# A change to a kernel

A Trainium2 kernel in raw Bass. Each change is traced through the code before it is run; then its result is given, and at the end why.

## The inputs

From the reference program:

~~~python
kernel_name = 'mk_dlrm_tower_d1_rec_r8_75a49c'
~~~

The reference program's inputs, by name, type and shape:

~~~text
dense_ctx: float32 [1024, 16]
ids: int32 [1024, 26]
tbl_0: float32 [12500, 32]
tbl_1: float32 [1250, 32]
tbl_2: float32 [1250, 32]
tbl_3: float32 [125000, 32]
tbl_4: float32 [1000, 32]
tbl_5: float32 [125000, 32]
tbl_6: float32 [125000, 32]
tbl_7: float32 [1000, 32]
tbl_8: float32 [12500, 32]
tbl_9: float32 [1000, 32]
tbl_10: float32 [1000, 32]
tbl_11: float32 [125000, 32]
tbl_12: float32 [12500, 32]
tbl_13: float32 [12500, 32]
tbl_14: float32 [1000, 32]
tbl_15: float32 [125000, 32]
tbl_16: float32 [125000, 32]
tbl_17: float32 [1000, 32]
tbl_18: float32 [1000, 32]
tbl_19: float32 [1250, 32]
tbl_20: float32 [125000, 32]
tbl_21: float32 [1000, 32]
tbl_22: float32 [12500, 32]
tbl_23: float32 [1000, 32]
tbl_24: float32 [12500, 32]
tbl_25: float32 [1000, 32]
W_top1: float32 [272, 512]
b_top1: float32 [512]
W_top2: float32 [512, 256]
b_top2: float32 [256]
W_top3: float32 [256, 1]
L0_rec_W1: float32 [128, 26, 26]
L0_rec_b1: float32 [128]
L0_rec_W2: float32 [128, 128, 26]
L0_rec_b2: float32 [128]
~~~

## The kernel

This version passes the check below. Parts that the changes do not touch are left out, as marked.

~~~python
from contextlib import ExitStack
import concourse.bass as bass
from concourse import mybir
F32 = mybir.dt.float32
I32 = mybir.dt.int32
BF16 = mybir.dt.bfloat16
ALU = mybir.AluOpType
ACT = mybir.ActivationFunctionType
AXIS = mybir.AxisListType
def build_tower(nc, dense, ids, tables, w_top1, b_top1, w_top2, b_top2, w_top3, w1, b1, w2, b2, out, gram_rows):
    B, DC = dense.shape
    NF = len(tables)
    K = tables[0].shape[1]
    H = w1.shape[0]
    N1, N2 = w_top1.shape[1], w_top2.shape[1]
    P = 128
    Q = P // K
    BT = P // Q
    UB = BT // 2
    TILES = B // P
    C1, C2 = N1 // P, N2 // P
    GA, GT = 8, 10
    T0 = 2 * GA
    assert NF == 2 * GA + GT and K == 32 and H == P
    RUNS = [(17, 2, 1), (21, 3, 2)]
    PICKED = [f + step * i for f, n, step in RUNS for i in range(n)]
    NX, CH, PARTS = len(PICKED), 8, 3
    XP = tables[PICKED[0]].shape[0] // CH
    assert all(tables[f].shape[0] == XP * CH for f in PICKED) and XP <= P
    GATHERED_T = [f for f in range(T0, NF) if f not in PICKED]
    DG = 5
    DR = DG * DC
    def n_pairs(n):
        return n * (n + 1) // 2
    R_AA, R_UU = 0, n_pairs(GA)
    R_TT = 2 * n_pairs(GA)
    R_ONE = R_TT + n_pairs(GT)
    R1 = R_ONE + 1
    assert R1 == P
    N_AU = GA * GA
    R2 = N_AU + T0
    RS = R1 + R2
    L1, L2 = 1 + NF, GT + 1
    QS = NF + 2
    X_T = R1
    X_AU = X_T + T0 * GT
    RW = X_AU + N_AU
    NC2 = GT // 2
    NV = NF + NC2
    G0 = 7 * T0
    G1 = N_AU + 3 * T0
    assert RW <= 512 and 2 * N_AU == P and (GT - 7) * T0 == G1 - N_AU
    WA, WT = GA // 2 - 1, GT // 2 - 1
    S_U = GA + WA
    S_T = 2 * S_U
    SLOTS = S_T + GT + WT
    UNITS = 4
    with ExitStack() as ctx:
        def sb(name, shape, dt=F32):
            return ctx.enter_context(nc.sbuf_tensor(name, shape, dt))
        def ps(name):
            return ctx.enter_context(nc.psum_tensor(name, [P, 512], F32))
        def sem(name):
            return ctx.enter_context(nc.semaphore(name))
# ... lines 65 to 67 left out
        m1 = early[:, 0:L1 * P]
        m2 = early[:, L1 * P:(L1 + NC2) * P]
        ms = early[:, (L1 + NC2) * P:(L1 + NC2 + GT) * P]
        pairs = sb("pairs", [P, UNITS, UB, RS])
        odd = pairs[:, UNITS // 2:].rearrange("p u b r -> p (u b r)")
        ids_first = odd[0:XP, 0:2 * NX * P]
        hot_first = odd[0:XP, 2 * NX * P:2 * NX * P + NX * CH * P // 2].bitcast(BF16)
        parts = sb("parts", [XP, PARTS, NX * CH * K])
        row_i = sb("row_i", [XP, CH], I32)
        row_f = sb("row_f", [XP, CH])
        ids_f = sb("ids_f", [P, NX, TILES])
        ids_t = sb("ids_t", [NX * TILES, P])
        block_e = sb("block_e", [P, UNITS, UB, Q, QS])
        cin = sb("cin", [P, NF * RW])[:]
        ids_rest = cin[0:XP, 0:(TILES - 2) * NX * P]
        hot_rest = cin[0:XP, (TILES - 2) * NX * P:(TILES - 2) * NX * P + NX * CH * P // 2].bitcast(BF16)
        w1_sym = sb("w1_sym", [P, RW])[:]
        gw_rows = sb("gw_rows", [P, G0 + G1])[:]
        cubic_w = sb("cubic_w", [P, NV, H])
        w2_raw = cubic_w[:].rearrange("p v h -> p (v h)")[:, 0:NF * H]
        gram_w = sb("gram_w", [P, 3, H])
        gram = sb("gram", [P, 2, P])
        rows_e = sb("rows_e", [P, 2, NF * K])
        emb_t = sb("emb_t", [P, SLOTS, BT])
        wt1 = sb("wt1", [P, 2, N1])
        wt2 = sb("wt2", [P, C1, N2])
# ... lines 94 to 101 left out
        dense_w = sb("dense_w", [DR, 2, N1], BF16)
        later = sb("later", [DR, 2])
        dense_rest = z_sb[:].rearrange("p c b -> p (c b)")
        assert TILES * DC <= P
        w_dense = acts[0:DC].rearrange("p c b -> p (c b)")[:, 0:N1]
        w_repeat = acts[0:DC].rearrange("p c b -> p (c b)")[:, N1:N1 + DR]
        w_words = [cin[0:DR, 6400 + i * N1:6400 + (i + 1) * N1] for i in range(4)]
        assert 2 * DR <= X_AU - X_T and TILES <= GT and 6400 + 4 * N1 <= NF * RW
        y_sb = sb("y_sb", [1, 2, P])
        ids_all = sb("ids_all", [P, TILES, NF], I32)
        ident = sb("ident", [P, P])
        bias1 = sb("bias1", [P, C1])
        bias2 = sb("bias2", [P, C2])
        bias_in = sb("bias_in", [P, 2])
        bias_z = sb("bias_z", [P, 1])
        ring = [ps(f"ring{i}") for i in range(4)]
        z_bank, hot_p = ps("z_bank"), ps("hot_p")
        z2_bank, z1_bank = z_bank[:, 0:P], z_bank[:, P:2 * P]
        h2_bank = ps("h2_bank")
        emb_p = ps("emb_p")
        t_p = hot_p[:, 0:GT * BT]
        def view(base, off, *dims):
            return bass.AP(base.tensor, base.offset + off, [list(base.ap[0])] + [list(d) for d in dims])
        HIGH = 1
        def upper_half(words, *dims):
            return view(words.bitcast(BF16), HIGH, *[[2 * step, n] for step, n in dims])
        upper = parts[:].rearrange("p j r -> p (j r)").bitcast(BF16)
        BIG = 1
        def upper_part(j):
            return view(upper, j * NX * CH * K * 2 + BIG, [2, NX * CH * K])
        pairs_flat = [pairs[:, u].rearrange("p b r -> p (b r)") for u in range(UNITS)]
        block_flat = [block_e[:, u].rearrange("p b q f -> p (b q f)") for u in range(UNITS)]
        emb = emb_t[:].rearrange("p s b -> p (s b)")
        ids_in, w1_in, w2_in, b_in = sem("ids_in"), sem("w1_in"), sem("w2_in"), sem("b_in")
        dense_in, w_dense_in, mlp_in = sem("dense_in"), sem("w_dense_in"), sem("mlp_in")
        raw_in, ids_out = sem("raw_in"), sem("ids_out")
# ... lines 138 to 141 left out
        ident0, ident_ready, row_ready = sem("ident0"), sem("ident_ready"), sem("row_ready")
# ... lines 143 to 146 left out
        consts, split, hot_ready, picked = sem("consts"), sem("split"), sem("hot_ready"), sem("picked")
        dense_parts, w_ready, w_left = sem("dense_parts"), sem("w_ready"), sem("w_left")
        w_repeated = sem("w_repeated")
# ... lines 150 to 152 left out
        odd_zeroed, w_copied, w_parts = sem("odd_zeroed"), sem("w_copied"), sem("w_parts")
        z_ready, h2_ready, y_ready = sem("z_ready"), sem("h2_ready"), sem("y_ready")
        F_IDS = 0
        F_SPREAD = F_IDS + 1
        F_DENSE = F_SPREAD + -(-2 * NX // 4)
        F_W2T = F_DENSE + 4
        F_GW = F_W2T + -(-NF // 4)
        F_CIN = F_GW + 1
        W_AU, W_T = X_AU + N_AU - R1, X_AU - R1
        CIN = [(f, 2, W_AU) for f in range(0, T0, 2)] + [(f, min(3, NF - f), W_T) for f in range(T0, NF, 3)]
        F_CIN_A, F_CIN_U, F_CW = F_CIN + GA // 2, F_CIN + GA, F_CIN + len(CIN)
        F_M0 = F_CW + -(-NV // 4)
        HALF = 6
        F_T1 = F_M0 + 2 * HALF
        PER_TILE = 2 * HALF + C1
        def half_fill(k, h):
            return F_M0 + h * HALF if k == 0 else F_T1 + (k - 1) * PER_TILE + h * (HALF + C1)
        def layer1_fill(k):
            return F_T1 + k * PER_TILE + (HALF if k < TILES - 1 else 0)
        def half_end(k, h):
            return half_fill(k, h) + HALF
        PLAN = [(1, 0, 4), (1, 4, 4), (2, 0, 8), (1, 8, 4), (1, 12, 4), (2, 8, 8)]
        assert len(PLAN) == HALF
        CW = [*range(T0, NF), *range(NF, NV), *range(T0)]
        EMB_AU, EMB = 5, 8
        MADE_AU, MADE_T = 5, 2
        MADE_H0, MADE = MADE_AU + MADE_T, 2 * (MADE_AU + MADE_T) + Q
        DIAG = 3 * Q
        N_INIT = Q + 1
        N_CONSTS = 1 + len(RUNS)
        N_W1, N_GW = 21, 3
        N_FOLD, N_FOLD_T, N_FOLD_CROSS = 35, 16, 17
        WARM_UP = (8, 2, 4)
        N_UNUSED, N_DENSE = 4, 6
        N_SPLIT, N_RUNS = PARTS - 1, len(RUNS)
        def rotations(n, d):
            if d == 0:
                return [(0, n, 0)]
            if 2 * d == n:
                return [(0, d, 0)]
            return [(0, n - d, 0), (n - d, d, n)]
        def batch(k):
            return slice(k * P, (k + 1) * P)
        def diagonal(source, at, u, h, q, c0, n):
            lanes = slice(q * K, (q + 1) * K)
            return (view(block_flat[u][lanes], q * QS + 1 + c0, [Q * QS, UB], [1, n]),
                    view(source[lanes], at * BT + h * UB, [1, UB], [BT, n]))
        ids_rows = gram_rows.rearrange("i l b -> (i l) b")[GT * T0:GT * T0 + NX * TILES, :]
        def spread_ids(engine, k, dst):
            src = bass.AP(ids_rows.tensor, ids_rows.offset + k * P, [[0, XP], [TILES * P, NX], [1, P]])
            engine.dma_start(dst.rearrange("p (x s) -> p x s", s=P), src).then_inc(ids_spread[k], 16)
        block = ctx.enter_context(nc.Block())
        @block.sync
        def _(sp):
            sp.dma_start(ids_all[:], ids.rearrange("(t p) f -> p t f", p=P)).then_inc(ids_in, 16)
            sp.dma_start(w_dense, w_top1[2 * P:2 * P + DC, :]).then_inc(w_dense_in, 16)
            sp.dma_start(w1_raw, w1.rearrange("h i j -> h (i j)")).then_inc(w1_in, 16)
            sp.dma_start(bias_in[:, 0:1], b1.rearrange("(h a) -> h a", a=1)).then_inc(b_in, 16)
            sp.dma_start(bias_in[:, 1:2], b2.rearrange("(h a) -> h a", a=1)).then_inc(b_in, 16)
            for x, f in enumerate(PICKED):
                sp.dma_start(parts[:, 0, x * CH * K:(x + 1) * CH * K],
                             tables[f].rearrange("(p c) k -> p (c k)", c=CH)).then_inc(raw_in, 16)
            sp.wait_ge(drained, F_IDS + 1)
            sp.dma_start(ids_rows, ids_t[:]).then_inc(ids_out, 16)
            sp.dma_start(wt1[:, 0:2, :], w_top1[0:2 * P, :].rearrange("(c p) n -> p c n", p=P)).then_inc(mlp_in, 16)
            sp.dma_start(wt2[:], w_top2.rearrange("(c p) n -> p c n", p=P)).then_inc(mlp_in, 16)
            with nc.allow_non_contiguous_dma(reason="small vectors onto the partitions"):
                sp.dma_start(wt3[:], w_top3.rearrange("(c p) a -> p (c a)", p=P)).then_inc(mlp_in, 16)
                sp.dma_start(bias1[:], b_top1.rearrange("(c p) -> p c", p=P)).then_inc(mlp_in, 16)
                sp.dma_start(bias2[:], b_top2.rearrange("(c p) -> p c", p=P)).then_inc(mlp_in, 16)
            rows = gram_rows.rearrange("i l b -> (i l) b")
            singles = rows[0:GT * T0, :].rearrange("(t s) b -> s t b", s=T0)
            def store(k):
                sp.wait_ge(y_ready, k + 1)
                sp.dma_start(out[batch(k), :].rearrange("b a -> a b"), y_sb[:, k % 2, :]).then_inc(y_out[k % 2], 16)
            sp.wait_ge(ids_out, 16)
            for k in range(TILES):
                sp.wait_ge(drained, half_end(k, 1))
                sp.dma_start(singles, ms[N_AU:R2].rearrange("p (t b) -> p t b", b=P)).then_inc(gram_out, 16)
                sp.wait_ge(gram_out, k * 16 + 16)
                sp.dma_start(gram[0:G0, 0, :], rows[0:G0, :]).then_inc(gram_in, 16)
                sp.dma_start(gram[N_AU:G1, 1, :], rows[G0:GT * T0, :]).then_inc(gram_in, 16)
                if k + 2 < TILES:
                    spread_ids(sp, k + 2, ids_rest[:, k * NX * P:(k + 1) * NX * P])
                if k:
                    store(k - 1)
            store(TILES - 1)
            for slot in range(2):
                sp.wait_ge(y_out[slot], TILES // 2 * 16)
        @block.gpsimd
        def _(pool):
            nc.gpsimd.memset(ident[:], 0.0).then_inc(ident0, 1)
            pool.wait_ge(ident0, 1)
            nc.gpsimd.affine_select(out=ident[:], in_=ident[:], pattern=[[-1, P]], compare_op=ALU.not_equal,
                                    fill=1.0, base=0, channel_multiplier=1).then_inc(ident_ready, 1)
            nc.gpsimd.iota(row_i[:], pattern=[[1, CH]], base=0, channel_multiplier=CH).then_inc(row_ready, 1)
            pool.wait_ge(ids_in, 16)
            for k in range(TILES):
                for f in [*range(T0), *GATHERED_T]:
                    if k >= 2 and f == 0:
                        pool.wait_ge(emb_ready, (k - 2) * EMB + EMB_AU)
                    if k >= 2 and f == T0:
                        pool.wait_ge(emb_ready, (k - 2) * EMB + EMB)
                    nc.gpsimd.indirect_dma_start(
                        out=rows_e[:, k % 2, f * K:(f + 1) * K], out_offset=None, in_=tables[f],
                        in_offset=bass.IndirectOffsetOnAxis(ap=ids_all[:, k, f:f + 1], axis=0),
                    ).then_inc(gathered[k % 2][0 if f < T0 else 1], 16)
        @block.vector
        def _(dve):
            def add(dst, a, b, signal):
                nc.vector.tensor_tensor(dst, a, b, ALU.add).then_inc(signal, 1)
            def copy(dst, src, signal):
                nc.vector.tensor_copy(dst, src).then_inc(signal, 1)
            def dense_rows_parts():
                words = dense_rows[:].rearrange("p t c -> p (t c)")
                left = [dense_rest[:, i * P:i * P + TILES * DC] for i in range(2)]
                at = T0 * RW + R1
                dve.wait_ge(dense_in, 16)
                nc.vector.memset(view(cin, at + 9 * DC, [RW, TILES], [1, DC]), 0.0).then_inc(dense_parts, 1)
                nc.vector.tensor_tensor(left[0], words, upper_half(words, (1, TILES * DC)),
                                        ALU.subtract).then_inc(dense_parts, 1)
                copy(view(cin, at, [RW, TILES], [3 * DC, 3], [1, DC]),
                     upper_half(words, (DC, TILES), (0, 3), (1, DC)), dense_parts)
                dve.wait_ge(dense_parts, 2)
                nc.vector.tensor_tensor(left[1], left[0], upper_half(left[0], (1, TILES * DC)),
                                        ALU.subtract).then_inc(dense_parts, 1)
                copy(view(cin, at + DC, [RW, TILES], [3 * DC, 3], [1, DC]),
                     upper_half(left[0], (DC, TILES), (0, 3), (1, DC)), dense_parts)
                dve.wait_ge(dense_parts, 4)
                copy(view(cin, at + 2 * DC, [RW, TILES], [3 * DC, 3], [1, DC]),
                     view(left[1], 0, [DC, TILES], [0, 3], [1, DC]), dense_parts)
            def dense_weights_left():
                words, first, rest, second = w_words
                dve.wait_ge(w_copied, 1)
                dve.wait_ge(w_ready, 3)
                nc.vector.scalar_tensor_tensor(first, upper_half(words, (1, N1)), later[:, 0:1], words, ALU.mult,
                                               ALU.add).then_inc(w_left, 1)
                nc.vector.tensor_tensor(rest, words, upper_half(words, (1, N1)), ALU.subtract).then_inc(w_left, 1)
                dve.wait_ge(w_left, 2)
                nc.vector.scalar_tensor_tensor(second, upper_half(rest, (1, N1)), later[:, 1:2], rest, ALU.mult,
                                               ALU.add).then_inc(w_left, 1)
            nc.vector.memset(block_e[:, 0], 0.0).then_inc(zeroed, 1)
            dve.wait_ge(ids_in, 16)
            x = 0
            for f, n, step in RUNS:
                copy(ids_f[:, x:x + n, :], view(ids_all[:].rearrange("p t f -> p (t f)"), f, [step, n], [NF, TILES]), consts)
                x += n
            dve.wait_ge(row_ready, 1)
            copy(row_f[:], row_i[:], consts)
            dense_rows_parts()
            dve.wait_ge(consts, N_CONSTS)
            for c, row in enumerate((3 * DC, DC)):
                nc.vector.tensor_scalar(later[:, c:c + 1], row_f[0:DR, 0:1], float(row * CH), -1.0, ALU.is_ge,
                                        ALU.mult).then_inc(w_ready, 1)
            dve.wait_ge(ident_ready, 1)
            copy(view(w_repeat, 0, [DC, DG], [1, DC]), view(ident[0:DC, :], 0, [0, DG], [1, DC]), w_ready)
            nc.vector.memset(block_e[:, 1], 0.0).then_inc(zeroed, 1)
            dve.wait_ge(w1_in, 16)
            dve.wait_ge(b_in, 32)
# ... lines 312 to 323 left out
            add(view(w1_sym, X_AU, [GA, GA], [1, GA]), view(w1_raw, GA, [NF, GA], [1, GA]),
                view(w1_raw, GA * NF, [1, GA], [NF, GA]), w1_ready)
            nc.vector.tensor_scalar(bias_z[:], bias_in[:, 1:2], float(K), None, ALU.mult).then_inc(bias_ready, 1)
            dve.wait_ge(w1_ready, N_W1)
            copy(view(gw_rows, 0, [T0, 7], [1, T0]), view(w1_sym, X_T, [1, 7], [GT, T0]), gw_ready)
# ... lines 329 to 331 left out
            FOLD_AA_U = (R_AA, GA, 0, 1, GA, GA, X_AU, GA, 1)
            FOLD_T = (R_AA, GA, 0, 2, T0, GT, X_T, GT, 1)
            FOLD_UU_A = (R_UU, GA, GA, 1, 0, GA, X_AU, 1, GA)
            FOLD_TT = (R_TT, GT, T0, 1, 0, T0, X_T, 1, GT)
            def cells_unused():
                for row, n, f0 in ((R_AA, GA, 0), (R_UU, GA, GA), (R_TT, GT, T0)):
                    nc.vector.memset(view(cin, f0 * RW + row, [RW, n], [1, n_pairs(n)]), 0.0).then_inc(no_cells, 1)
                nc.vector.memset(view(cin, R_ONE, [RW, NF]), 0.0).then_inc(no_cells, 1)
            def fold(row, n, f0, groups, l0, nl, x0, xi, xl):
                for d in range(n // 2 + 1):
                    for i, m, wrap in rotations(n, d):
                        j = i + d - wrap
                        dst = view(cin, l0 * RW + row + d * n + i, [n_pairs(n), groups], [RW, nl], [1, m])
                        of_i, of_j = (view(cin, (f0 + outer) * RW + x0 + other * xi,
                                           [GA * (RW + xi), groups], [xl, nl], [RW + xi, m])
                                      for outer, other in ((i, j), (j, i)))
                        if d == 0:
                            copy(dst, of_i, folded)
                        else:
                            add(dst, of_i, of_j, folded)
            def fold_cross():
                add(view(cross, 0, [N_AU, GT], [GA, GA], [1, GA]),
                    view(cin, GA * RW + X_T, [1, GT], [GT, GA], [RW, GA]),
                    view(cin, X_T + GA * GT, [1, GT], [RW, GA], [GT, GA]), folded)
            def fold_weights():
                dve.wait_ge(drained, F_CIN_A)
                fold(*FOLD_AA_U)
                dve.wait_ge(drained, F_CIN_U)
                fold(*FOLD_T)
                fold_cross()
                fold(*FOLD_UU_A)
                dve.wait_ge(drained, F_CW)
                fold(*FOLD_TT)
            def ones_row(tile):
                at = tile * 2 * UB * RS + R_ONE
                nc.vector.memset(view(pairs[:].rearrange("p u b r -> p (u b r)"), at, [RS, 2 * UB]),
                                 1.0).then_inc(init_ready, 1)
            def ones(tile):
                dve.wait_ge(odd_zeroed if tile else zeroed, UNITS // 2)
                blocks = block_e[:, 2 * tile:2 * tile + 2].rearrange("p u b q f -> p (u b q f)")
                for q in range(Q):
                    nc.vector.memset(view(blocks[q * K:(q + 1) * K], q * QS, [Q * QS, 2 * UB], [QS - 1, 2]),
                                     1.0).then_inc(init_ready, 1)
                ones_row(tile)
                dve.wait_ge(init_ready, (tile + 1) * N_INIT)
            def split_tables():
                dve.wait_ge(raw_in, NX * 16)
                for j in range(PARTS - 1):
                    if j:
                        dve.wait_ge(split, j)
                    nc.vector.tensor_tensor(parts[:, j + 1, :], parts[:, j, :], upper_part(j),
                                            ALU.subtract).then_inc(split, 1)
            def one_hot(k):
                if k == 0:
                    dve.wait_ge(consts, N_CONSTS)
                    dve.wait_ge(drained, F_DENSE)
                elif k == 1:
                    dve.wait_ge(ring_full, F_M0)
                else:
                    dve.wait_ge(ids_spread[k], 16)
                src, j = (ids_first, k) if k < 2 else (ids_rest, k - 2)
                dst = hot_rest if k else hot_first
                for c in range(CH):
                    nc.vector.tensor_scalar(dst[:, c * NX * P:(c + 1) * NX * P], src[:, j * NX * P:(j + 1) * NX * P],
                                            row_f[:, c:c + 1], None, ALU.is_equal).then_inc(hot_ready, 1)
            def add_parts(k):
                dve.wait_ge(hot_full, k + 1)
                x = 0
                for f, n, step in RUNS:
                    nc.vector.tensor_reduce(
                        view(rows_e[:, k % 2, :], f * K, [step * K, n], [1, K]),
                        view(hot_p[:], x * PARTS * K, [PARTS * K, n], [1, K], [K, PARTS]),
                        AXIS.X, ALU.add).then_inc(picked, 1)
                    x += n
            def transposed(k, dst, f, n):
                nc.vector.transpose(dst, rows_e[:, k % 2, f * K:(f + n) * K]).then_inc(emb_ready, 1)
            def slots(s, n):
                return view(emb, s * BT, [1, n * BT])
            def product(bank, u, at, a, b, *dims):
                dst = view(pairs_flat[u], at, [RS, UB], *[[d, n] for d, _, _, n in dims])
                in0 = view(bank, a, [1, UB], *[[x * BT, n] for _, x, _, n in dims])
                in1 = view(emb, b, [1, UB], *[[y * BT, n] for _, _, y, n in dims])
                nc.vector.tensor_tensor(dst, in0, in1, ALU.mult).then_inc(pairs_ready, 1)
            def transpose_au(k):
                dve.wait_ge(gathered[k % 2][0], (k // 2 + 1) * 16 * T0)
                if k:
                    dve.wait_ge(pairs_ready, k * MADE)
                    dve.wait_ge(diag_ready, k * DIAG)
                transposed(k, slots(0, GA), 0, GA)
                transposed(k, slots(S_U, GA), GA, GA)
                transposed(k, emb_p[:, 0:T0 * BT], 0, T0)
                transposed(k, slots(GA, WA), 0, WA)
                transposed(k, slots(S_U + GA, WA), GA, WA)
                dve.wait_ge(emb_ready, k * EMB + EMB_AU)
# ... lines 426 to 440 left out
            def transpose_t(k):
                dve.wait_ge(gathered[k % 2][1], (k // 2 + 1) * 16 * len(GATHERED_T))
                dve.wait_ge(picked, (k + 1) * N_RUNS)
                transposed(k, slots(S_T, GT), T0, GT)
                transposed(k, t_p, T0, GT)
                transposed(k, slots(S_T + GT, WT), T0, WT)
                dve.wait_ge(emb_ready, k * EMB + EMB)
            def products_t(k, h):
                u = k % 2 * 2 + h
                half = GT // 2
                product(t_p, u, R_TT, h * UB, S_T * BT + h * UB, (GT, 0, 1, half), (1, 1, 1, GT))
                product(t_p, u, R_TT + half * GT, h * UB, (S_T + half) * BT + h * UB, (1, 1, 1, half))
                if h == 1:
                    for q in range(Q):
                        copy(*diagonal(t_p, 0, u, h, q, T0, GT), pairs_ready)
            def make_tile(k):
                transpose_au(k)
                products_au(k, 0)
                add_parts(k)
                transpose_t(k)
                products_t(k, 0)
                products_au(k, 1)
                products_t(k, 1)
            one_hot(0)
            ones(0)
            cells_unused()
            split_tables()
            fold_weights()
            make_tile(0)
            one_hot(1)
            dense_weights_left()
            dve.wait_ge(hot_ready, 2 * CH)
            ones(1)
            for k in range(1, TILES):
                make_tile(k)
                if k + 1 < TILES:
                    one_hot(k + 1)
        @block.tensor
        def _(pe):
            def warm_up(n):
                for _ in range(n):
                    nc.tensor.matmul(z1_bank, ident[:], ident[:], start=True, stop=True)
            def ring_bank(n):
                if n >= 4:
                    pe.wait_ge(drained, n - 3)
                return ring[n % 4]
            pe.wait_ge(ident_ready, 1)
            warm_up(WARM_UP[0])
            pe.wait_ge(consts, N_CONSTS)
            nc.tensor.transpose(ring[F_IDS][0:NX * TILES, 0:P], ids_f[:].rearrange("p x t -> p (x t)"),
                                ident[:]).then_inc(ring_full, 1)
            warm_up(WARM_UP[1])
            for n in range(F_SPREAD, F_DENSE):
                bank = ring_bank(n)
                pe.wait_ge(drained, F_IDS + 1)
                for c, i in enumerate(range((n - F_SPREAD) * 4, min((n - F_SPREAD) * 4 + 4, 2 * NX))):
                    k, x = divmod(i, NX)
                    mm = nc.tensor.matmul(bank[0:XP, c * P:(c + 1) * P],
                                          view(ident[0:NX * TILES, :], x * TILES + k, [0, XP]), ids_t[:],
                                          start=True, stop=True)
                mm.then_inc(ring_full, 1)
            pe.wait_ge(dense_parts, N_DENSE)
            for n in range(4):
                bank = ring_bank(F_DENSE + n)
                for i in range(4):
                    c, k = n // 2, n % 2 * 4 + i
                    mm = nc.tensor.transpose(bank[0:DR, i * P:(i + 1) * P],
                                             view(cin, (T0 + k) * RW + R1 + c * DR, [1, DR]), ident[:])
                mm.then_inc(ring_full, 1)
            pe.wait_ge(w_dense_in, 16)
            pe.wait_ge(w_ready, 3)
            nc.tensor.matmul(h2_bank[0:DR, 0:N1], w_repeat, w_dense, start=True, stop=True).then_inc(w_repeated, 1)
            warm_up(WARM_UP[2])
            pe.wait_ge(w2_in, 16)
            w2v = w2_raw.rearrange("h (i l) -> h i l", l=NF)
            for n in range(F_W2T, F_GW):
                bank = ring_bank(n)
                for c, f in enumerate(range((n - F_W2T) * 4, min((n - F_W2T) * 4 + 4, NF))):
                    mm = nc.tensor.transpose(bank[:, c * H:(c + 1) * H], w2v[:, :, f], ident[:])
                mm.then_inc(ring_full, 1)
            pe.wait_ge(gw_ready, N_GW)
            bank = ring_bank(F_GW)
            nc.tensor.transpose(bank[:, 0:H], w1_sym[:, 0:R1], ident[:])
            nc.tensor.transpose(bank[0:G0, H:2 * H], gw_rows[:, 0:G0], ident[:])
            nc.tensor.transpose(bank[0:G1, 2 * H:3 * H], gw_rows[:, G0:G0 + G1], ident[:]).then_inc(ring_full, 1)
            pe.wait_ge(drained, F_GW)
            for n, (f0, fields, cols) in enumerate(CIN):
                bank = ring_bank(F_CIN + n)
                for c in range(fields):
                    mm = nc.tensor.matmul(bank[:, c * cols:(c + 1) * cols], w2_t[:, (f0 + c) * H:(f0 + c + 1) * H],
                                          w1_sym[:, R1:R1 + cols], start=True, stop=True)
                mm.then_inc(ring_full, 1)
            def pick_rows(k):
                if k == 0:
                    pe.wait_ge(split, N_SPLIT)
                pe.wait_ge(hot_ready, (k + 1) * CH)
                if k:
                    pe.wait_ge(picked, k * N_RUNS)
                    pe.wait_ge(pairs_ready, k * MADE)
                hot = hot_rest if k else hot_first
                for x in range(NX):
                    for c in range(CH):
                        mm = nc.tensor.matmul(hot_p[:, x * PARTS * K:(x + 1) * PARTS * K],
                                              hot[:, (c * NX + x) * P:(c * NX + x + 1) * P],
                                              view(upper, (x * CH + c) * K * 2 + BIG, [NX * CH * K * 2, PARTS], [2, K]),
                                              start=(c == 0), stop=(c == CH - 1))
                mm.then_inc(hot_full, 1)
            def moments(k, h):
                u = k % 2 * 2 + h
                pe.wait_ge(diag_ready, 2 * Q if k == 0 and h == 0 else k * DIAG + DIAG)
                pe.wait_ge(pairs_ready, k * MADE + (MADE, MADE_H0)[h == 0])
                for s, (stationary, b0, nb) in enumerate(PLAN):
                    bank = ring_bank(half_fill(k, h) + s)
                    r0, rows, f0, cols = (0, R1, 0, L1) if stationary == 1 else (R1, R2, 1 + T0, L2)
                    for b in range(b0, b0 + nb):
                        to = (b - b0) * Q * cols
                        mm = nc.tensor.matmul(bank[0:rows, to:to + Q * cols], pairs[:, u, b, r0:r0 + rows],
                                              view(block_flat[u], b * Q * QS + f0, [QS, Q], [1, cols]),
                                              start=True, stop=True)
                    mm.then_inc(ring_full, 1)
            def cubic_weights():
                for n in range(F_CW, F_M0):
# ... lines 563 to 582 left out
            def sums(k):
                pe.wait_ge(drained, half_end(k, 1))
                for c, v in enumerate(CW):
                    rhs = m1[:, (1 + v) * P:(2 + v) * P] if v < NF else m2[:, (v - NF) * P:(v - NF + 1) * P]
                    mm = nc.tensor.matmul(z2_bank[:, 0:P], cubic_w[:, c, :], rhs, start=(c == 0), stop=(c == NV - 1))
                nc.tensor.matmul(z1_bank[:, 0:P], gram_w[:, 0, :], m1[:, 0:P], start=True, stop=False)
                pe.wait_ge(gram_in, k * 32 + 32)
                nc.tensor.matmul(z1_bank[:, 0:P], gram_w[0:G0, 1, :], gram[0:G0, 0, :], start=False, stop=False)
                nc.tensor.matmul(z1_bank[:, 0:P], gram_w[0:G1, 2, :], gram[0:G1, 1, :],
                                 start=False, stop=True).then_inc(z_full, 1)
            def layer1(k):
                if k == 0:
                    pe.wait_ge(w_parts, 2)
                for m in range(C1):
                    bank = ring_bank(layer1_fill(k) + m)
                    cols = slice(m * P, (m + 1) * P)
                    for g in range(2):
                        nc.tensor.matmul(bank[:, 0:P], dense_w[:, g, cols], dense_t[:, g, batch(k)],
                                         start=(g == 0), stop=False)
                    pe.wait_ge(z_ready, k * 2 + 1)
                    nc.tensor.matmul(bank[:, 0:P], wt1[:, 1, cols], z_sb[:, 1, :], start=False, stop=False)
                    pe.wait_ge(z_ready, k * 2 + 2)
                    nc.tensor.matmul(bank[:, 0:P], wt1[:, 0, cols], z_sb[:, 0, :],
                                     start=False, stop=True).then_inc(ring_full, 1)
            def layer2(k):
                for m in range(C2):
                    for c in range(C1):
                        if m == 0:
                            pe.wait_ge(drained, layer1_fill(k) + c + 1)
                        mm = nc.tensor.matmul(h2_bank[:, m * P:(m + 1) * P], wt2[:, c, m * P:(m + 1) * P],
                                              h1_sb[:, c, :], start=(c == 0), stop=(c == C1 - 1))
                mm.then_inc(h2_full, 1)
            def layer3(k):
                pe.wait_ge(h2_ready, k * C2 + C2)
                for c in range(C2):
                    mm = nc.tensor.matmul(h2_bank[0:1, C2 * P:(C2 + 1) * P], wt3[:, c:c + 1], h2_sb[:, c, :],
                                          start=(c == 0), stop=(c == C2 - 1))
                mm.then_inc(y_full, 1)
            pick_rows(0)
            pe.wait_ge(no_cells, N_UNUSED)
            cubic_weights()
            pe.wait_ge(init_ready, N_INIT)
            moments(0, 0)
            moments(0, 1)
            pick_rows(1)
            sums(0)
            pe.wait_ge(init_ready, 2 * N_INIT)
            pe.wait_ge(mlp_in, 16 * 5)
            for k in range(1, TILES):
                moments(k, 0)
# ... lines 633 to 643 left out
        def _(act):
            act.dma_start(w2_raw, w2.rearrange("h i l -> h (i l)")).then_inc(w2_in, 16)
            act.dma_start(dense_rows[:], dense.rearrange("(t p) c -> p t c", p=P)).then_inc(dense_in, 16)
            def drain(n, dst, rows, cols):
                act.wait_ge(ring_full, n + 1)
                nc.scalar.activation(dst, ring[n % 4][0:rows, 0:cols], ACT.Copy).then_inc(drained, 1)
            act.wait_ge(ident_ready, 1)
            def zero_blocks(u):
                dst = block_flat[u].rearrange("p (a b) -> p a b", b=P)
                nc.scalar.activation(dst, view(ident[:], 0, [0, UB * Q * QS // P], [1, P]), ACT.Copy,
                                     scale=0.0).then_inc(odd_zeroed, 1)
            zero_blocks(2)
            drain(F_IDS, ids_t[:], NX * TILES, P)
            for n in range(F_SPREAD, F_DENSE):
                at = (n - F_SPREAD) * 4 * P
                cols = min(4 * P, 2 * NX * P - at)
                drain(n, ids_first[:, at:at + cols], XP, cols)
            for n in range(4):
                drain(F_DENSE + n, dense_t[:, n // 2, n % 2 * 4 * P:(n % 2 + 1) * 4 * P], DR, 4 * P)
            zero_blocks(3)
            for n in range(F_W2T, F_GW):
                at = (n - F_W2T) * 4 * H
                cols = min(4 * H, NF * H - at)
                drain(n, w2_t[:, at:at + cols], P, cols)
            act.wait_ge(ring_full, F_GW + 1)
            nc.scalar.activation(gram_w[:, 0, :], ring[F_GW % 4][:, 0:H], ACT.Copy)
            nc.scalar.activation(gram_w[0:G0, 1:3, :].rearrange("p c h -> p (c h)"), ring[F_GW % 4][0:G0, H:3 * H],
                                 ACT.Copy).then_inc(drained, 1)
            for n, (f0, fields, cols) in enumerate(CIN):
                drain(F_CIN + n, view(cin, f0 * RW + R1, [RW, fields], [1, cols]), P, fields * cols)
            def diagonals_au(k, h):
                act.wait_ge(emb_ready, k * EMB + 2)
                for q in range(Q):
                    lanes = slice(q * K, (q + 1) * K)
                    nc.scalar.activation(
                        view(block_flat[k % 2 * 2 + h][lanes], q * QS + 1, [Q * QS, UB], [GA, 2], [1, GA]),
                        view(emb[lanes], h * UB, [1, UB], [S_U * BT, 2], [BT, GA]), ACT.Copy).then_inc(diag_ready, 1)
            def diagonals_t(k):
                act.wait_ge(emb_ready, k * EMB + EMB_AU + 1)
                for q in range(Q):
                    nc.scalar.activation(*diagonal(emb, S_T, k % 2 * 2, 0, q, T0, GT), ACT.Copy).then_inc(diag_ready, 1)
            def moments(k, h):
                for s, (stationary, b0, nb) in enumerate(PLAN):
                    n = half_fill(k, h) + s
                    bank = ring[n % 4]
                    act.wait_ge(ring_full, n + 1)
                    at = h * UB + b0
                    to, blocks = [BT, Q], [1, nb]
                    if stationary == 1:
                        nc.scalar.activation(view(m1, at, to, [P, L1], blocks),
                                             view(bank[:], 0, [L1, Q], [1, L1], [Q * L1, nb]),
                                             ACT.Copy).then_inc(drained, 1)
                        continue
                    low = slice(0, N_AU)
                    for odd in range(2):
                        nc.scalar.activation(view(m2[odd * N_AU:(odd + 1) * N_AU], at, to, [P, NC2], blocks),
                                             view(bank[low], odd, [L2, Q], [2, NC2], [Q * L2, nb]), ACT.Copy)
                    nc.scalar.activation(view(gram[low].rearrange("p c b -> p (c b)"), P + at, to, blocks),
                                         view(bank[low], GT, [L2, Q], [Q * L2, nb]), ACT.Copy)
                    nc.scalar.activation(view(ms[N_AU:R2], at, to, [P, GT], blocks),
                                         view(bank[N_AU:R2], 0, [L2, Q], [1, GT], [Q * L2, nb]),
                                         ACT.Copy).then_inc(drained, 1)
            def sums(k):
                act.wait_ge(z_full, k + 1)
                nc.scalar.activation(z_sb[:, 1, :], z2_bank[:, 0:P], ACT.Identity, bias=bias_z[:]).then_inc(z_ready, 1)
                nc.scalar.activation(z_sb[:, 0, :], z1_bank[:, 0:P], ACT.Copy).then_inc(z_ready, 1)
            def layer1(k):
                for m in range(C1):
                    n = layer1_fill(k) + m
                    act.wait_ge(ring_full, n + 1)
                    nc.scalar.activation(h1_sb[:, m, :], ring[n % 4][:, 0:P], ACT.Relu,
                                         bias=bias1[:, m:m + 1]).then_inc(drained, 1)
            def layer2(k):
                act.wait_ge(h2_full, k + 1)
                for m in range(C2):
                    nc.scalar.activation(h2_sb[:, m, :], h2_bank[:, m * P:(m + 1) * P], ACT.Relu,
                                         bias=bias2[:, m:m + 1]).then_inc(h2_ready, 1)
            def layer3(k):
                act.wait_ge(y_full, k + 1)
                if k >= 2:
                    act.wait_ge(y_out[k % 2], k // 2 * 16)
                nc.scalar.activation(y_sb[:, k % 2, :], h2_bank[0:1, C2 * P:(C2 + 1) * P],
                                     ACT.Copy).then_inc(y_ready, 1)
            cw = cubic_w[:].rearrange("p v h -> p (v h)")
            def drain_weights(n):
                at = (n - F_CW) * 4 * H
                cols = min(4 * H, NV * H - at)
                drain(n, cw[:, at:at + cols], P, cols)
            for n in range(F_CW, F_M0 - 4):
                drain_weights(n)
            act.wait_ge(init_ready, N_INIT)
            diagonals_au(0, 0)
            drain_weights(F_M0 - 4)
            diagonals_t(0)
            for n in range(F_M0 - 3, F_M0):
                drain_weights(n)
            diagonals_au(0, 1)
            act.wait_ge(w_repeated, 1)
            nc.scalar.activation(w_words[0], h2_bank[0:DR, 0:N1], ACT.Copy).then_inc(w_copied, 1)
            moments(0, 0)
            moments(0, 1)
            act.wait_ge(w_left, 3)
            for g in range(2):
                nc.scalar.activation(dense_w[:, g, :], upper_half(w_words[1 + 2 * g], (1, N1)),
                                     ACT.Copy).then_inc(w_parts, 1)
            act.wait_ge(bias_ready, 1)
            act.wait_ge(mlp_in, 16 * 5)
            for k in range(1, TILES):
                diagonals_au(k, 0)
# ... lines 753 to 766 left out
_TABLES = [f"tbl_{f}" for f in range(26)]
_INS = ["dense_ctx", "ids"] + _TABLES + ["W_top1", "b_top1", "W_top2", "b_top2", "W_top3",
                                         "L0_rec_W1", "L0_rec_b1", "L0_rec_W2", "L0_rec_b2"]
def kernel(**inputs):
# ... lines 771 to 776 left out
    for name in _INS:
        a = _np.ascontiguousarray(inputs[name])
        arrays[f"in_{name}_dram"] = a
        aps[name] = nc.dram_tensor(f"in_{name}_dram", a.shape, _mybir.dt.from_np(a.dtype), kind="ExternalInput").ap()
    out = nc.dram_tensor("out_0_dram", (inputs["dense_ctx"].shape[0], 1), _mybir.dt.float32, kind="ExternalOutput").ap()
    gram_rows = nc.dram_tensor("gram_rows", (13, 26, 128), _mybir.dt.float32, kind="Internal").ap()
# ... lines 783 to 788 left out
~~~

## The check

Each version is built for the chip and then run in the instruction-level simulator with its race detector on. The run must end, and the outputs must be finite and agree with the reference within bounds. A version can fail by a data race, a semaphore race, a deadlock, NaN or inf, wrong values, a read of memory that it has not written, or a refusal by the build. The simulator fills memory that was never written with NaN and refuses most reads of bytes that still belong to an earlier tile.

## Change 1, to the kernel above

~~~diff
--- before.py
+++ after.py
@@ -22,11 +22,17 @@
     GA, GT = 8, 10
     T0 = 2 * GA
     assert NF == 2 * GA + GT and K == 32 and H == P
-    RUNS = [(17, 2, 1), (21, 3, 2)]
+    RUNS = [(17, 2, 1), (21, 3, 2), (19, 1, 1)]
     PICKED = [f + step * i for f, n, step in RUNS for i in range(n)]
-    NX, CH, PARTS = len(PICKED), 8, 3
+    NX, CH, CH_LAST, PARTS = len(PICKED), 8, 10, 3
+    CHUNKS = [CH] * (NX - 1) + [CH_LAST]
     XP = tables[PICKED[0]].shape[0] // CH
-    assert all(tables[f].shape[0] == XP * CH for f in PICKED) and XP <= P
+    assert all(tables[f].shape[0] == XP * n for f, n in zip(PICKED, CHUNKS)) and XP <= P
+    CHUNK0 = [x * CH for x in range(NX)]
+    N_CHUNKS = sum(CHUNKS)
+    HOTS = N_CHUNKS * P
+    def hot_at(x, c):
+        return (c * (NX - 1) + x if x < NX - 1 else CH * (NX - 1) + c) * P
     GATHERED_T = [f for f in range(T0, NF) if f not in PICKED]
     DG = 5
     DR = DG * DC
@@ -71,18 +77,18 @@
         pairs = sb("pairs", [P, UNITS, UB, RS])
         odd = pairs[:, UNITS // 2:].rearrange("p u b r -> p (u b r)")
         ids_first = odd[0:XP, 0:2 * NX * P]
-        hot_first = odd[0:XP, 2 * NX * P:2 * NX * P + NX * CH * P // 2].bitcast(BF16)
-        parts = sb("parts", [XP, PARTS, NX * CH * K])
-        row_i = sb("row_i", [XP, CH], I32)
-        row_f = sb("row_f", [XP, CH])
+        hot_first = odd[0:XP, 2 * NX * P:2 * NX * P + HOTS // 2].bitcast(BF16)
+        parts = sb("parts", [XP, PARTS, N_CHUNKS * K])
+        row_i = sb("row_i", [XP, CH + CH_LAST], I32)
+        row_f = sb("row_f", [XP, CH + CH_LAST])
         ids_f = sb("ids_f", [P, NX, TILES])
         ids_t = sb("ids_t", [NX * TILES, P])
         block_e = sb("block_e", [P, UNITS, UB, Q, QS])
         cin = sb("cin", [P, NF * RW])[:]
         ids_rest = cin[0:XP, 0:(TILES - 2) * NX * P]
-        hot_rest = cin[0:XP, (TILES - 2) * NX * P:(TILES - 2) * NX * P + NX * CH * P // 2].bitcast(BF16)
-        w1_sym = sb("w1_sym", [P, RW])[:]
-        gw_rows = sb("gw_rows", [P, G0 + G1])[:]
+        hot_rest = cin[0:XP, (TILES - 2) * NX * P:(TILES - 2) * NX * P + HOTS // 2].bitcast(BF16)
+        w1_at = UNITS // 2 * UB * RS - RW - G0 - G1
+        w1_sym, gw_rows = odd[:, w1_at:w1_at + RW], odd[:, w1_at + RW:w1_at + RW + G0 + G1]
         cubic_w = sb("cubic_w", [P, NV, H])
         w2_raw = cubic_w[:].rearrange("p v h -> p (v h)")[:, 0:NF * H]
         gram_w = sb("gram_w", [P, 3, H])
@@ -105,8 +111,10 @@
         assert TILES * DC <= P
         w_dense = acts[0:DC].rearrange("p c b -> p (c b)")[:, 0:N1]
         w_repeat = acts[0:DC].rearrange("p c b -> p (c b)")[:, N1:N1 + DR]
-        w_words = [cin[0:DR, 6400 + i * N1:6400 + (i + 1) * N1] for i in range(4)]
-        assert 2 * DR <= X_AU - X_T and TILES <= GT and 6400 + 4 * N1 <= NF * RW
+        wt2_flat = wt2[:].rearrange("p c n -> p (c n)")
+        w_words = [wt2_flat[0:DR, i * N1:(i + 1) * N1] for i in range(2)]
+        w_words += [cin[0:DR, i * N1:(i + 1) * N1] for i in range(4, 6)]
+        assert 2 * DR <= X_AU - X_T and TILES <= GT and 2 * N1 <= C1 * N2 and 2 * NX * P <= 4 * N1 and 6 * N1 <= (TILES - 2) * NX * P
         y_sb = sb("y_sb", [1, 2, P])
         ids_all = sb("ids_all", [P, TILES, NF], I32)
         ident = sb("ident", [P, P])
@@ -118,6 +126,10 @@
         z_bank, hot_p = ps("z_bank"), ps("hot_p")
         z2_bank, z1_bank = z_bank[:, 0:P], z_bank[:, P:2 * P]
         h2_bank = ps("h2_bank")
+        def picked_at(x):
+            if x < NX - 1:
+                return hot_p[:, x * PARTS * K:(x + 1) * PARTS * K]
+            return h2_bank[:, (C2 + 1) * P:(C2 + 1) * P + PARTS * K]
         emb_p = ps("emb_p")
         t_p = hot_p[:, 0:GT * BT]
         def view(base, off, *dims):
@@ -128,7 +140,7 @@
         upper = parts[:].rearrange("p j r -> p (j r)").bitcast(BF16)
         BIG = 1
         def upper_part(j):
-            return view(upper, j * NX * CH * K * 2 + BIG, [2, NX * CH * K])
+            return view(upper, j * N_CHUNKS * K * 2 + BIG, [2, N_CHUNKS * K])
         pairs_flat = [pairs[:, u].rearrange("p b r -> p (b r)") for u in range(UNITS)]
         block_flat = [block_e[:, u].rearrange("p b q f -> p (b q f)") for u in range(UNITS)]
         emb = emb_t[:].rearrange("p s b -> p (s b)")
@@ -183,6 +195,7 @@
         N_W1, N_GW = 21, 3
         N_FOLD, N_FOLD_T, N_FOLD_CROSS = 35, 16, 17
         WARM_UP = (8, 2, 4)
+        N_HOT = CH + CH_LAST
         N_UNUSED, N_DENSE = 4, 6
         N_SPLIT, N_RUNS = PARTS - 1, len(RUNS)
         def rotations(n, d):
@@ -210,12 +223,11 @@
             sp.dma_start(bias_in[:, 0:1], b1.rearrange("(h a) -> h a", a=1)).then_inc(b_in, 16)
             sp.dma_start(bias_in[:, 1:2], b2.rearrange("(h a) -> h a", a=1)).then_inc(b_in, 16)
             for x, f in enumerate(PICKED):
-                sp.dma_start(parts[:, 0, x * CH * K:(x + 1) * CH * K],
-                             tables[f].rearrange("(p c) k -> p (c k)", c=CH)).then_inc(raw_in, 16)
+                sp.dma_start(parts[:, 0, CHUNK0[x] * K:(CHUNK0[x] + CHUNKS[x]) * K],
+                             tables[f].rearrange("(p c) k -> p (c k)", c=CHUNKS[x])).then_inc(raw_in, 16)
             sp.wait_ge(drained, F_IDS + 1)
             sp.dma_start(ids_rows, ids_t[:]).then_inc(ids_out, 16)
             sp.dma_start(wt1[:, 0:2, :], w_top1[0:2 * P, :].rearrange("(c p) n -> p c n", p=P)).then_inc(mlp_in, 16)
-            sp.dma_start(wt2[:], w_top2.rearrange("(c p) n -> p c n", p=P)).then_inc(mlp_in, 16)
             with nc.allow_non_contiguous_dma(reason="small vectors onto the partitions"):
                 sp.dma_start(wt3[:], w_top3.rearrange("(c p) a -> p (c a)", p=P)).then_inc(mlp_in, 16)
                 sp.dma_start(bias1[:], b_top1.rearrange("(c p) -> p c", p=P)).then_inc(mlp_in, 16)
@@ -232,6 +244,9 @@
                 sp.wait_ge(gram_out, k * 16 + 16)
                 sp.dma_start(gram[0:G0, 0, :], rows[0:G0, :]).then_inc(gram_in, 16)
                 sp.dma_start(gram[N_AU:G1, 1, :], rows[G0:GT * T0, :]).then_inc(gram_in, 16)
+                if k == 0:
+                    sp.wait_ge(w_parts, 2)
+                    sp.dma_start(wt2[:], w_top2.rearrange("(c p) n -> p c n", p=P)).then_inc(mlp_in, 16)
                 if k + 2 < TILES:
                     spread_ids(sp, k + 2, ids_rest[:, k * NX * P:(k + 1) * NX * P])
                 if k:
@@ -245,7 +260,8 @@
             pool.wait_ge(ident0, 1)
             nc.gpsimd.affine_select(out=ident[:], in_=ident[:], pattern=[[-1, P]], compare_op=ALU.not_equal,
                                     fill=1.0, base=0, channel_multiplier=1).then_inc(ident_ready, 1)
-            nc.gpsimd.iota(row_i[:], pattern=[[1, CH]], base=0, channel_multiplier=CH).then_inc(row_ready, 1)
+            for c, n in ((0, CH), (CH, CH_LAST)):
+                nc.gpsimd.iota(row_i[:, c:c + n], pattern=[[1, n]], base=0, channel_multiplier=n).then_inc(row_ready, 1)
             pool.wait_ge(ids_in, 16)
             for k in range(TILES):
                 for f in [*range(T0), *GATHERED_T]:
@@ -297,7 +313,7 @@
             for f, n, step in RUNS:
                 copy(ids_f[:, x:x + n, :], view(ids_all[:].rearrange("p t f -> p (t f)"), f, [step, n], [NF, TILES]), consts)
                 x += n
-            dve.wait_ge(row_ready, 1)
+            dve.wait_ge(row_ready, 2)
             copy(row_f[:], row_i[:], consts)
             dense_rows_parts()
             dve.wait_ge(consts, N_CONSTS)
@@ -391,16 +407,19 @@
                     dve.wait_ge(ids_spread[k], 16)
                 src, j = (ids_first, k) if k < 2 else (ids_rest, k - 2)
                 dst = hot_rest if k else hot_first
-                for c in range(CH):
-                    nc.vector.tensor_scalar(dst[:, c * NX * P:(c + 1) * NX * P], src[:, j * NX * P:(j + 1) * NX * P],
-                                            row_f[:, c:c + 1], None, ALU.is_equal).then_inc(hot_ready, 1)
+                for x, n, chunks, row in ((0, NX - 1, CH, 0), (NX - 1, 1, CH_LAST, CH)):
+                    for c in range(chunks):
+                        at = hot_at(x, c)
+                        nc.vector.tensor_scalar(dst[:, at:at + n * P], src[:, (j * NX + x) * P:(j * NX + x + n) * P],
+                                                row_f[:, row + c:row + c + 1], None,
+                                                ALU.is_equal).then_inc(hot_ready, 1)
             def add_parts(k):
                 dve.wait_ge(hot_full, k + 1)
                 x = 0
                 for f, n, step in RUNS:
                     nc.vector.tensor_reduce(
                         view(rows_e[:, k % 2, :], f * K, [step * K, n], [1, K]),
-                        view(hot_p[:], x * PARTS * K, [PARTS * K, n], [1, K], [K, PARTS]),
+                        view(picked_at(x), 0, [PARTS * K, n], [1, K], [K, PARTS]),
                         AXIS.X, ALU.add).then_inc(picked, 1)
                     x += n
             def transposed(k, dst, f, n):
@@ -469,7 +488,7 @@
             make_tile(0)
             one_hot(1)
             dense_weights_left()
-            dve.wait_ge(hot_ready, 2 * CH)
+            dve.wait_ge(hot_ready, 2 * N_HOT)
             ones(1)
             for k in range(1, TILES):
                 make_tile(k)
@@ -499,6 +518,9 @@
                                           view(ident[0:NX * TILES, :], x * TILES + k, [0, XP]), ids_t[:],
                                           start=True, stop=True)
                 mm.then_inc(ring_full, 1)
+            pe.wait_ge(w_dense_in, 16)
+            pe.wait_ge(w_ready, 3)
+            nc.tensor.matmul(h2_bank[0:DR, 0:N1], w_repeat, w_dense, start=True, stop=True).then_inc(w_repeated, 1)
             pe.wait_ge(dense_parts, N_DENSE)
             for n in range(4):
                 bank = ring_bank(F_DENSE + n)
@@ -507,9 +529,6 @@
                     mm = nc.tensor.transpose(bank[0:DR, i * P:(i + 1) * P],
                                              view(cin, (T0 + k) * RW + R1 + c * DR, [1, DR]), ident[:])
                 mm.then_inc(ring_full, 1)
-            pe.wait_ge(w_dense_in, 16)
-            pe.wait_ge(w_ready, 3)
-            nc.tensor.matmul(h2_bank[0:DR, 0:N1], w_repeat, w_dense, start=True, stop=True).then_inc(w_repeated, 1)
             warm_up(WARM_UP[2])
             pe.wait_ge(w2_in, 16)
             w2v = w2_raw.rearrange("h (i l) -> h i l", l=NF)
@@ -533,17 +552,23 @@
             def pick_rows(k):
                 if k == 0:
                     pe.wait_ge(split, N_SPLIT)
-                pe.wait_ge(hot_ready, (k + 1) * CH)
+                    pe.wait_ge(w_copied, 1)
+                pe.wait_ge(hot_ready, (k + 1) * N_HOT)
                 if k:
                     pe.wait_ge(picked, k * N_RUNS)
                     pe.wait_ge(pairs_ready, k * MADE)
                 hot = hot_rest if k else hot_first
                 for x in range(NX):
-                    for c in range(CH):
-                        mm = nc.tensor.matmul(hot_p[:, x * PARTS * K:(x + 1) * PARTS * K],
-                                              hot[:, (c * NX + x) * P:(c * NX + x + 1) * P],
-                                              view(upper, (x * CH + c) * K * 2 + BIG, [NX * CH * K * 2, PARTS], [2, K]),
-                                              start=(c == 0), stop=(c == CH - 1))
+                    if x == NX - 1:
+                        if k >= 2:
+                            pe.wait_ge(h2_ready, (k - 1) * C2)
+                        if k >= 3:
+                            pe.wait_ge(y_ready, k - 2)
+                    for c in range(CHUNKS[x]):
+                        at = hot_at(x, c)
+                        mm = nc.tensor.matmul(picked_at(x), hot[:, at:at + P],
+                                              view(upper, (CHUNK0[x] + c) * K * 2 + BIG, [N_CHUNKS * K * 2, PARTS], [2, K]),
+                                              start=(c == 0), stop=(c == CHUNKS[x] - 1))
                 mm.then_inc(hot_full, 1)
             def moments(k, h):
                 u = k % 2 * 2 + h
@@ -614,6 +639,7 @@
                 mm.then_inc(h2_full, 1)
             def layer3(k):
                 pe.wait_ge(h2_ready, k * C2 + C2)
+                pe.wait_ge(picked, min(k + 3, TILES) * N_RUNS)
                 for c in range(C2):
                     mm = nc.tensor.matmul(h2_bank[0:1, C2 * P:(C2 + 1) * P], wt3[:, c:c + 1], h2_sb[:, c, :],
                                           start=(c == 0), stop=(c == C2 - 1))
@@ -658,6 +684,8 @@
                 at = (n - F_SPREAD) * 4 * P
                 cols = min(4 * P, 2 * NX * P - at)
                 drain(n, ids_first[:, at:at + cols], XP, cols)
+            act.wait_ge(w_repeated, 1)
+            nc.scalar.activation(w_words[0], h2_bank[0:DR, 0:N1], ACT.Copy).then_inc(w_copied, 1)
             for n in range(4):
                 drain(F_DENSE + n, dense_t[:, n // 2, n % 2 * 4 * P:(n % 2 + 1) * 4 * P], DR, 4 * P)
             zero_blocks(3)
@@ -738,8 +766,6 @@
             for n in range(F_M0 - 3, F_M0):
                 drain_weights(n)
             diagonals_au(0, 1)
-            act.wait_ge(w_repeated, 1)
-            nc.scalar.activation(w_words[0], h2_bank[0:DR, 0:N1], ACT.Copy).then_inc(w_copied, 1)
             moments(0, 0)
             moments(0, 1)
             act.wait_ge(w_left, 3)
~~~

### Trace

1. The hunks in order.
 - Constants: RUNS gains (19,1,1), so NX goes from 5 to 6. CHUNKS = [8,8,8,8,8,10], N_CHUNKS 50, HOTS 6400, and hot_at is new.
 - Buffers: hot_first, hot_rest, parts, row_i and row_f grow. w1_sym and gw_rows move into `odd`.
 - w_words: two move into wt2, two into cin at 2048..3072.
 - picked_at puts the sixth table in h2_bank. upper_part gets the new stride, N_HOT = 18.
 - SP: raw loads by CHUNKS; the wt2 load moves behind `w_parts`.
 - Pool: two iotas. DVE: `row_ready` 2, one_hot in two groups, add_parts through picked_at, `hot_ready` 2*N_HOT.
 - PE: the w_repeat matmul moves earlier; pick_rows and layer3 get waits.
 - ACT: the w_words[0] copy moves earlier.

2. Sizes. RW = 128+160+64 = 352, RS = 128+80 = 208, G0 = G1 = 112. The dense loop runs k = 0..7, so TILES = 8. C2 is at most 2 by the new slice, and the assert `2 * NX * P <= 4 * N1` needs N1 >= 384; the whole-bank use `h2_bank[0:DR, 0:N1]` allows at most 512, so N1 = 512, C1 = 4. With N2 = 256, `2 * N1 <= C1 * N2` is 1024 <= 1024, and 6*N1 = 3072 <= 6*6*128 = 4608. The asserts hold.

3. Does `odd` hold everything? It has 2*16*208 = 6656 words. ids_first takes 0..1536, hot_first 1536..4736, w1_sym 6080..6432, gw_rows 6432..6656. No overlap at setup. The next writer of these bytes is ones(1), then tile 1's products, both on DVE. DVE has passed `ring_full, F_M0` in one_hot(1), so every GW, CIN and cubic matmul has completed. Lines of cubic_weights are left out, but any read there falls before fill F_M0 too. For hot_first, add_parts(0) waited `hot_full` 1. Closed.

4. cin: ids_rest 0..4608, hot_rest 4608..7808 of 9152, w_words[2] 2048..2560, w_words[3] 2560..3072. Can an id DMA overwrite w_words? Slices k = 2 and 3 cover 1536..3072. SP passes `sp.wait_ge(w_parts, 2)` at k = 0, before any spread; w_parts follows ACT's `w_left` 3, so DVE's uses are also finished. DVE writes these words only after one_hot(1)'s `ring_full, F_M0`, when the folded weights have been read. Closed.

5. wt2 as scratch. ACT writes w_words[0], DVE reads it after `w_copied`, writes w_words[1], and ACT reads that before w_parts. The wt2 DMA waits for w_parts 2. mlp_in still gets five increments: wt1, wt3, bias1, bias2, wt2. Does this close a cycle? PE reaches `mlp_in, 80` after sums(0), which needs gram_in 32, issued by SP before the new wait. ACT produces w_parts before its own mlp_in wait. Of the ring fills, DVE needs only those before F_M0. No cycle.

6. Early w_repeat. PE waits w_dense_in and w_ready 3. DVE gives these after ids, dense rows, row_ready and ident_ready, none of which needs a PE result. F_DENSE is 1+3 = 4 as before; ACT drains fills 0..3 and then waits w_repeated, which PE issues right after fill 3. PE's dense fills then need drained 1..4, already given. No deadlock. Bytes of `words` are written before dense_weights_left reads them.

7. Counts. consts: three id copies plus row_f = 4 = N_CONSTS. row_ready: 2. hot_ready: 8+10 = 18 per tile. picked: 3 per tile, N_RUNS = 3. GATHERED_T is 16, 20, 22, 24, with its length in the wait. ids_t has 48 rows; ids_rows ends at 160+48 = 208 of 338. The last ident column is 5*8+7 = 47.

8. Index check. For x < 5, hot_at = (5c+x)*128, and one_hot writes 640 columns at 640c. For x = 5, (40+c)*128 up to 6400. row_f[:, 8+c] = 10p+c, matching the `(p c)` load with c=10, and later's use of column 0 is still 8p. parts for x=5 sit at chunks 40..49; the matmul offset (40+c)*64+1 and stride 3200 between parts match upper_part. add_parts' third run writes f = 19 from h2_bank 384..480, inside the bank. The moving and stationary operands stay bf16 in SBUF. Values agree.

9. h2_bank is now shared by PE, ACT and DVE. The Trainium skill's PSUM page says any two engines on one bank and quadrant collide, even at disjoint columns. Lines 633-643 (PE loop) and 753-766 (ACT) are left out. Fill numbers show moments(k,0), layer1(k-1), moments(k,1).
 - pick_rows(0): waits `w_copied`, so ACT's whole-bank read is over.
 - pick_rows(1): waits picked 3, so DVE's first read is over.
 - layer2(0) against add_parts(1): layer2(0) follows moments(1,0), whose wait is pairs_ready MADE+MADE_H0 = 18+7. Those seven include products_t(1,0), behind add_parts(1) on DVE through `picked`. Closed.
 - pick_rows(k), k >= 2: h2_ready (k-1)*2 covers ACT's read of layer2(k-2); y_ready k-2 covers layer3(k-3). Middle trip k = 4: h2_ready 6, tiles 0..2; y_ready 2, tiles 0 and 1.
 - layer3(k) waits picked for tiles up to k+2: layer3(2) waits 15, tiles 0..4, so add_parts(4) is over. layer2(3) comes after it. Last: min(10,8)*3 = 24.

10. Correction of MADE in step 9: MADE = 2*(5+2)+4 = 18, as used. Does the layer3 wait deadlock? layer3(k) needs pick_rows(k+2) issued earlier on PE. The printed waits fit this order: layer2(k), pick_rows(k+2), layer3(k). The unseen loop would decide it. DVE's add_parts(k+2) needs diagonals of tile k+1, which moments(k+1) already required, and the spread issued in SP's trip k before its store. Nothing printed makes a cycle.

11. Accumulation bits. start=True in h2_bank clears the bank's bits. The layer2, layer3 and sixth-table groups each run from start to stop on PE without another group between their matmuls, so none loses its sum.

12. Space. parts grows by 960 words (3840 B), rows and ids_f by about 112 B; w1_sym and gw_rows give back 2304 B. Net about +1.6 KiB. Lines 65-67 and 94-101 hide some allocations, so the total cannot be formed; the visible part is large, which leaves a build risk.

13. Weighing: no printed line gives a race, missing writer or wrong index. The riskiest new access is the sixth table's slot in h2_bank, closed by `pe.wait_ge(picked, min(k + 3, TILES) * N_RUNS)` together with the h2_ready and y_ready waits. Remaining doubt is the unseen loop order and the SBUF total. The forecast is a pass.

Verdict before the run: it passes the check (chance of passing: 80 in 100).

### Result

The version passed the check.

## Why change 1 passed

A near version failed with a data race:

~~~text
PsumBankConflict: PSUM bank conflict (core 0): DVE READ(z_bank) and the earlier PE WRITE(z_bank) both use PSUM bank 4, partitions 0-31, and nothing orders them: the earlier instruction is PE instruction #340 and engine DVE is only synchronized with PE instructions through #330.
Prior Instruction I-1654 :  PE Matmult out=[dt.float32@z_bank_set:[[512, 128], [1, 128]]] in=[dt.float32@early_set+3328:[[5376, 128], [1, 128]], dt.float32@cubic_w_set+1152:[[3968, 128], [1, 128]]] start_tensor_calc=False stop_tensor_calc=False tile_size=(128, 128) tile_position=(0, 0) 
[cut]
~~~

From that version to this one (the hunks that bear on the fault; 3 others are left out):

~~~diff
--- before.py
+++ after.py
@@ -128,5 +130,5 @@
             if x < NX - 1:
                 return hot_p[:, x * PARTS * K:(x + 1) * PARTS * K]
-            return z_bank[:, 2 * P:2 * P + PARTS * K]
+            return h2_bank[:, (C2 + 1) * P:(C2 + 1) * P + PARTS * K]
         emb_p = ps("emb_p")
         t_p = hot_p[:, 0:GT * BT]
@@ -515,4 +519,7 @@
                                           start=True, stop=True)
                 mm.then_inc(ring_full, 1)
+            pe.wait_ge(w_dense_in, 16)
+            pe.wait_ge(w_ready, 3)
+            nc.tensor.matmul(h2_bank[0:DR, 0:N1], w_repeat, w_dense, start=True, stop=True).then_inc(w_repeated, 1)
             pe.wait_ge(dense_parts, N_DENSE)
             for n in range(4):
@@ -523,7 +530,4 @@
                                              view(cin, (T0 + k) * RW + R1 + c * DR, [1, DR]), ident[:])
                 mm.then_inc(ring_full, 1)
-            pe.wait_ge(w_dense_in, 16)
-            pe.wait_ge(w_ready, 3)
-            nc.tensor.matmul(h2_bank[0:DR, 0:N1], w_repeat, w_dense, start=True, stop=True).then_inc(w_repeated, 1)
             warm_up(WARM_UP[2])
             pe.wait_ge(w2_in, 16)
@@ -549,4 +553,5 @@
                 if k == 0:
                     pe.wait_ge(split, N_SPLIT)
+                    pe.wait_ge(w_copied, 1)
                 pe.wait_ge(hot_ready, (k + 1) * N_HOT)
                 if k:
@@ -555,4 +560,9 @@
                 hot = hot_rest if k else hot_first
                 for x in range(NX):
+                    if x == NX - 1:
+                        if k >= 2:
+                            pe.wait_ge(h2_ready, (k - 1) * C2)
+                        if k >= 3:
+                            pe.wait_ge(y_ready, k - 2)
                     for c in range(CHUNKS[x]):
                         at = hot_at(x, c)
@@ -630,4 +640,5 @@
             def layer3(k):
                 pe.wait_ge(h2_ready, k * C2 + C2)
+                pe.wait_ge(picked, min(k + 3, TILES) * N_RUNS)
                 for c in range(C2):
                     mm = nc.tensor.matmul(h2_bank[0:1, C2 * P:(C2 + 1) * P], wt3[:, c:c + 1], h2_sb[:, c, :],
@@ -674,4 +685,6 @@
                 cols = min(4 * P, 2 * NX * P - at)
                 drain(n, ids_first[:, at:at + cols], XP, cols)
+            act.wait_ge(w_repeated, 1)
+            nc.scalar.activation(w_words[0], h2_bank[0:DR, 0:N1], ACT.Copy).then_inc(w_copied, 1)
             for n in range(4):
                 drain(F_DENSE + n, dense_t[:, n // 2, n % 2 * 4 * P:(n % 2 + 1) * 4 * P], DR, 4 * P)
@@ -754,6 +767,4 @@
                 drain_weights(n)
             diagonals_au(0, 1)
-            act.wait_ge(w_repeated, 1)
-            nc.scalar.activation(w_words[0], h2_bank[0:DR, 0:N1], ACT.Copy).then_inc(w_copied, 1)
             moments(0, 0)
             moments(0, 1)
~~~

The weak place is the sixth table's PSUM slot. The near version's `picked_at` returned `z_bank[:, 2 * P:2 * P + PARTS * K]`. PE issues `pick_rows(1)` and then `sums(0)`, which writes `z2_bank` and `z1_bank` with no wait on `picked`. DVE's `add_parts` waits only for `hot_full`. The message fits: synchronized through #330, likely the last pick matmul. #340 is then the tenth sums matmul, and its operands agree: `cubic_w` +1152 is slot 9, `early` +3328 is block 26, and `CW[9]` is 25. The tile is likely 1.

The passing version uses `h2_bank`. `sums` never touches it, and each of its other users is fenced. `pick_rows(0)` waits `w_copied`, set by ACT's copy, which now runs early. Picks wait `h2_ready` from `k = 2` on and `y_ready` from `k = 3` on, so ACT's reads are over. `layer3` waits `pe.wait_ge(picked, min(k + 3, TILES) * N_RUNS)`, so DVE's read is over before PE writes again. `layer2(0)` is covered through `pairs_ready` in `moments(1, 0)`. The whole loop order is partly left out.

The rule is per bank and quadrant, not per column: the PSUM skill page states it and the message reports it.

On a chip. No chip run of this version is shown, and a pass in the simulator leaves that open.

The trace in hindsight. The forecast was right. Step 9 decided it: it applied the bank rule and tied the new slot's accesses in `h2_bank` to waits. Step 7 has a false number: "The last ident column is 5*8+7=47". In that view `k` is only 0 or 1, so the last column is 5*8+1 = 41; 47 is the last row of `ids_t`. Step 6 says that DVE gives both `w_dense_in` and `w_ready`. DVE gives only `w_ready`, and `w_dense_in` comes from SP's load of `w_dense`, which waits for nothing, so the conclusion of no deadlock stands. Step 2's bounds on N1 also admit 384, but the printed input `W_top1` is [272, 512], so N1 = 512 stands. Steps 9 and 10 rest on the left-out PE loop for where `pick_rows(k + 2)` stands before `layer3(k)`. The pass settles the doubt about that order in the simulator, and the one about the SBUF total in the build. The trace did not examine why `z_bank` would be a bad home; nothing printed to it required that.

To carry over. When a new result is placed in free columns of a PSUM bank that others use, check every engine's next access to the whole bank, and find the wait that orders the reader of the new slot before the next matmul there.
